# A change to a kernel

A Trainium2 kernel in raw Bass. Each change is traced through the code before it is run; then its result is given, and at the end why.

## The inputs

From the reference program:

~~~python
kernel_name = 'mk_xattn_ffn_d1_seqx_r2_273e36'
~~~

The reference program's inputs, by name, type and shape:

~~~text
x: float32 [4, 1024, 512]
ctx_1024: float32 [4, 1024, 512]
mask_Bx1xSxS2_bf1: bool [4, 1, 1024, 1024]
L0_xattn_w_q: float32 [512, 512]
L0_xattn_w_k: float32 [512, 512]
L0_xattn_w_v: float32 [512, 512]
L0_xattn_w_o: float32 [512, 512]
L0_xattn_rel_emb: float32 [2047, 16]
L0_ffn_w1: float32 [8, 512, 2048]
L0_ffn_b1: float32 [8, 2048]
L0_ffn_w2: float32 [8, 2048, 512]
L0_ffn_b2: float32 [8, 512]
~~~

## The kernel

This version passes the check below. Parts that the changes do not touch are left out, as marked.

~~~python
from contextlib import ExitStack
import concourse.bass as bass
from concourse import mybir
ALU = mybir.AluOpType
ACT = mybir.ActivationFunctionType
AXIS = mybir.AxisListType
F32 = mybir.dt.float32
F16 = mybir.dt.float16
BF16 = mybir.dt.bfloat16
I32 = mybir.dt.int32
U8 = mybir.dt.uint8
P = 128
DMA = 16
HI, LO = 0, 1
EPS = 1e-5
WEIGHT_SCALE = 64.0
OUT_SCALE = 16.0
SCORE_SCALE = 4.0
MASKED = -(2.0**100)
class Shapes:
    def __init__(self, x, rel_emb, w1):
        self.B, self.S, self.D = x.shape
        self.H = rel_emb.shape[1]
        self.DK = self.D // self.H
# ... lines 25 to 32 left out
        self.QT = self.S // P
# ... lines 34 to 37 left out
PASSES = [(HI, HI), (HI, LO), (LO, HI)]
def await_count(eng, signal, count):
    if not isinstance(count, int) or count > 0:
        eng.wait_ge(signal, count)
def settle(eng, gate):
    eng.sem_inc(gate, 1)
def project_phase(nc, s, io, scratch, keep):
    KT, TT, CH, D, NCH, QT = s.KT, s.TT, s.CH, s.D, s.NCH, s.QT
    with ExitStack() as ctx:
        sb = lambda name, shape, dt: ctx.enter_context(nc.sbuf_tensor(name, shape, dt))
        sem = lambda name: ctx.enter_context(nc.semaphore(name))
# ... lines 49 to 68 left out
        ps = ctx.enter_context(nc.psum_tensor("ps_project", [P, 8, 512], F32))
# ... lines 70 to 84 left out
        T_BANKS = M_BANKS = 4
        W_ITEMS = 4 * KT
        REL_ITEMS = s.REL // 512
        SETUP = W_ITEMS + REL_ITEMS
        assert SETUP % T_BANKS == 0
        T_CHUNK = 2 * KT
        M_CHUNK = 3 * TT
# ... lines 92 to 96 left out
        def wT_of(w, part):
            return keep["woT"][:, part] if w == 3 else wT[:, w, part]
        block = ctx.enter_context(nc.Block())
        @block.gpsimd
        def _(pool):
            ident, exchange, select = keep["ident"], keep["exchange"], keep["select"]
            pool.memset(ident[:], 0.0).then_inc(consts_ready, 1)
            pool.memset(exchange[:], 0.0).then_inc(consts_ready, 1)
            pool.memset(select[:], 1.0).then_inc(consts_ready, 1)
            pool.memset(minus_half[:], -0.5).then_inc(consts_ready, 1)
            await_count(pool, consts_ready, 4)
            pool.affine_select(out=ident[:], in_=ident[:], compare_op=ALU.not_equal, fill=1.0, base=0,
                               pattern=[[-1, P]], channel_multiplier=1).then_inc(consts_ready, 1)
            pool.affine_select(out=exchange[:], in_=exchange[:], compare_op=ALU.not_equal, fill=1.0,
                               base=-(P - 1), pattern=[[1, P]], channel_multiplier=1).then_inc(consts_ready, 1)
            pool.affine_select(out=select[:], in_=select[:], compare_op=ALU.is_equal, fill=0.0, base=0,
                               pattern=[[-1, 2], [-2, 4], [0, s.DK]], channel_multiplier=1).then_inc(consts_ready, 1)
            await_count(pool, consts_ready, 7)
            pool.tensor_copy(keep["exchange_b"][:], exchange[:]).then_inc(consts_ready, 1)
            def chunk(c):
                await_count(pool, x_normed, c * TT)
                pool.dma_start(x_in[:], x_rows[c]).then_inc(x_loaded, DMA)
                await_count(pool, mask_read, c)
                pool.dma_start(m_in[:], mask_rows[c]).then_inc(m_loaded, DMA)
                await_count(pool, moments_done, c + 1)
                settle(pool, pool_gate)
                pool.tensor_scalar(var_eps[:], moments[:, :, 1], 1.0, EPS, ALU.mult, ALU.add).then_inc(var_done, 1)
                await_count(pool, var_done, c + 1)
                pool.tensor_tensor(rstd[:], var_eps[:], minus_half[:], ALU.pow).then_inc(rstd_done, 1)
            chunk(0)
            with pool.Fori(1, NCH) as c:
                chunk(c)
        @block.scalar
        def _(act):
            for n in range(W_ITEMS):
                w, kt = n // KT, n % KT
                await_count(act, turned, n + 1)
                act.activation(wT_of(w, HI)[:, kt], ps[:, n % T_BANKS], ACT.Copy,
                               scale=WEIGHT_SCALE).then_inc(turned_hi, 1)
            for n in range(W_ITEMS, SETUP):
                await_count(act, turned, n + 1)
                act.activation(rel_rev[:, (n - W_ITEMS) * 512:(n - W_ITEMS + 1) * 512], ps[0:s.H, n % T_BANKS],
                               ACT.Copy, scale=SCORE_SCALE).then_inc(turned_hi, 1)
            await_count(act, b1_turned, 1)
            act.copy(keep["b1T"][:], ps[:, 4, 0:P]).then_inc(b1_kept, 1)
            def turned_high(c, dst, first):
                for kt in range(KT):
                    await_count(act, turned, SETUP + c * T_CHUNK + first + kt + 1)
                    act.copy(dst[:, HI, kt], ps[:, kt % T_BANKS]).then_inc(turned_hi, 1)
            def project_high(c, which):
                for j in range(TT):
                    item = which * TT + j
                    await_count(act, multiplied, c * M_CHUNK + item + 1)
                    bank = ps[:, 4 + item % M_BANKS]
                    if which == 1:
                        await_count(act, v_stored, c * TT * DMA)
                        act.activation(v_out[:, j], bank, ACT.Copy, scale=1 / WEIGHT_SCALE).then_inc(product_hi, 1)
                    else:
                        await_count(act, q_stored if which == 0 else k_stored, (c * TT if which == 0 else (c + 1) * TT) * DMA)
                        scale = 1 / WEIGHT_SCALE if which == 0 else SCORE_SCALE * s.DK**-0.5 / WEIGHT_SCALE
                        act.activation(qk_cut[:, j, HI], bank, ACT.Copy, scale=scale).then_inc(product_hi, 1)
            turned_high(0, cT, 0)
            turned_high(0, xT, KT)
            def chunk(c, more):
                project_high(c, 0)
                project_high(c, 1)
                if more:
                    turned_high(c + 1, cT, 0)
                project_high(c, 2)
                if more:
                    turned_high(c + 1, xT, KT)
            chunk(0, True)
            with act.Fori(1, NCH - 1) as c:
                chunk(c, True)
            chunk(NCH - 1, False)
        @block.vector
        def _(dve):
            dve.memset(rel_raw[:], 0.0).then_inc(rel_zeroed, 1)
            for n in range(W_ITEMS):
                w, kt = n // KT, n % KT
                await_count(dve, turned_hi, n + 1)
                dve.scalar_tensor_tensor(out=wT_of(w, LO)[:, kt], in0=ps[:, n % T_BANKS], scalar=WEIGHT_SCALE,
                                         in1=wT_of(w, HI)[:, kt], op0=ALU.mult, op1=ALU.subtract).then_inc(turned_lo, 1)
            def normalize(c):
                await_count(dve, x_loaded, (c + 1) * DMA)
                for t in range(TT):
                    dve.bn_stats(stats[:, t], x_in[:, t]).then_inc(stats_done, 1)
                await_count(dve, stats_done, (c + 1) * TT)
                settle(dve, dve_gate)
                for t in range(TT):
                    ins = dve.bn_aggr(moments[:, t], stats[:, t])
                ins.then_inc(moments_done, 1)
                await_count(dve, m_loaded, (c + 1) * DMA)
                dve.tensor_reduce(m_new[:], m_in[:], AXIS.XY, ALU.min).then_inc(mask_read, 1)
                await_count(dve, mask_read, c + 1)
                dve.tensor_tensor(m_min[:], m_min[:], m_new[:], ALU.min).then_inc(mask_min_done, 1)
                await_count(dve, mask_min_done, c + 2)
                await_count(dve, rstd_done, c + 1)
                if not isinstance(c, int):
                    await_count(dve, turned, SETUP + c * T_CHUNK)
                for t in range(TT):
                    dve.tensor_scalar(x_norm[:, t], x_in[:, t], moments[:, t, 0:1], rstd[:, t:t + 1],
                                      ALU.subtract, ALU.mult).then_inc(x_normed, 1)
            def turned_low(c, dst, first):
                for kt in range(KT):
                    await_count(dve, turned_hi, SETUP + c * T_CHUNK + first + kt + 1)
                    dve.tensor_tensor(dst[:, LO, kt], ps[:, kt % T_BANKS], dst[:, HI, kt],
                                      ALU.subtract).then_inc(turned_lo, 1)
            def project_low(c, which):
                for j in range(TT):
                    item = which * TT + j
                    await_count(dve, product_hi, c * M_CHUNK + item + 1)
                    scale = 1 / WEIGHT_SCALE if which == 0 else SCORE_SCALE * s.DK**-0.5 / WEIGHT_SCALE
                    dve.scalar_tensor_tensor(out=qk_cut[:, j, LO], in0=ps[:, 4 + item % M_BANKS], scalar=scale,
                                             in1=qk_cut[:, j, HI], op0=ALU.mult, op1=ALU.subtract).then_inc(product_lo, 1)
            dve.memset(m_min[:], 1.0).then_inc(mask_min_done, 1)
            await_count(dve, mask_min_done, 1)
            normalize(0)
            turned_low(0, cT, 0)
            turned_low(0, xT, KT)
            def chunk(c, more):
                if more:
                    normalize(c + 1)
                project_low(c, 0)
                if more:
                    turned_low(c + 1, cT, 0)
                project_low(c, 2)
                if more:
                    turned_low(c + 1, xT, KT)
            chunk(0, True)
            with dve.Fori(1, NCH - 1) as c:
                chunk(c, True)
            chunk(NCH - 1, False)
            await_count(dve, flag_turned, 1)
            dve.tensor_reduce(keep["all_kept"][:], ps[0:1, 0, 0:P], AXIS.X, ALU.min).then_inc(flag_kept, 1)
            await_count(dve, flag_kept, 1)
        @block.tensor
        def _(pe):
# ... lines 235 to 239 left out
            for n in range(SETUP):
# ... lines 241 to 245 left out
                for j in range(4):
# ... lines 247 to 249 left out
                    else:
                        z = (n - W_ITEMS) * 4 + j
                        ins = pe.transpose(ps[0:s.H, n % T_BANKS, j * P:(j + 1) * P],
                                           rel_raw[:, s.REL // P - 1 - z, :], exchange[:])
                ins.then_inc(turned, 1)
            def turn(c, src, perm, first):
                for kt in range(KT):
                    item = c * T_CHUNK + first + kt
                    await_count(pe, turned_hi, SETUP + item - T_BANKS + 1)
                    await_count(pe, turned_lo, W_ITEMS + item - T_BANKS + 1 if not (isinstance(c, int) and c == 0 and first == 0)
                               else W_ITEMS)
                    for t in range(TT):
                        ins = pe.transpose(ps[:, kt % T_BANKS, t * P:(t + 1) * P], src[:, t, kt * P:(kt + 1) * P], perm[:])
                    ins.then_inc(turned, 1)
            def turn_ctx(c):
                await_count(pe, c_loaded, (c + 1) * DMA)
                turn(c, c_in, ident, 0)
            def turn_x(c):
                await_count(pe, x_normed, (c + 1) * TT)
                turn(c, x_norm, exchange, KT)
# ... lines 270 to 278 left out
            def project_T(c, which, w, src):
                for j in range(TT):
# ... lines 281 to 283 left out
                    for n, (kt, a, b) in enumerate(steps):
                        ins = pe.matmul(bank, wT[:, w, a, kt, j * P:(j + 1) * P], src[:, b, kt],
                                        start=(n == 0), stop=(n == len(steps) - 1))
                    ins.then_inc(multiplied, 1)
            def project_v(c):
                for j in range(TT):
# ... lines 290 to 292 left out
                    for n, (kt, a, b) in enumerate(steps):
                        ins = pe.matmul(bank, cT[:, a, kt, j * P:(j + 1) * P], wT[:, 2, b, kt],
                                        start=(n == 0), stop=(n == len(steps) - 1))
                    ins.then_inc(multiplied, 1)
            def chunk(c, more):
                await_count(pe, turned_hi, SETUP + c * T_CHUNK + KT)
# ... lines 299 to 319 left out
        HEAD = s.DK * s.S
        half = s.S // CH
        def store_cut(sp, c, j, scratch_tensor):
            return sp.dma_start(
                bass.AP(scratch_tensor, (c // half) * (s.H * HEAD) + (c % half) * CH + j * s.HG * HEAD,
                        [[s.S, P], [s.NH * HEAD, 2], [1, CH]]), qk_cut[:, j])
        @block.sync
        def _(sp):
            for w in (1, 2, 0, 3):
                sp.dma_start(w_raw[:, w], weight_src[w].rearrange("(o p) i -> p o i", p=P)).then_inc(w_loaded, DMA)
            sp.dma_start(b1_raw[:], io["b1"].rearrange("e (f p) -> (e f) p", p=P)).then_inc(small_loaded, DMA)
            await_count(sp, rel_zeroed, 1)
            full = (s.REL // P - 1) * P
            sp.dma_start(rel_raw[:, 0:s.REL // P - 1, :],
                         io["rel_emb"][0:full, :].rearrange("(t p) h -> p t h", p=P)).then_inc(small_loaded, DMA)
            sp.dma_start(rel_raw[0:P - 1, s.REL // P - 1, :], io["rel_emb"][full:, :]).then_inc(small_loaded, DMA)
            sp.dma_start(c_in[:], ctx_rows[0]).then_inc(c_loaded, DMA)
            await_count(sp, turned_hi, SETUP)
            for b in range(s.B):
                sp.dma_start(scratch["rel"][b * s.H:(b + 1) * s.H, :], rel_rev[:]).then_inc(rel_rev_stored, DMA)
            def chunk(c, more):
                if more:
                    await_count(sp, turned, SETUP + c * T_CHUNK + KT)
                    sp.dma_start(c_in[:], ctx_rows[c + 1]).then_inc(c_loaded, DMA)
                for j in range(TT):
                    await_count(sp, product_lo, c * 2 * TT + j + 1)
                    store_cut(sp, c, j, scratch["k"]).then_inc(k_stored, DMA)
                for j in range(TT):
                    await_count(sp, product_hi, c * M_CHUNK + TT + j + 1)
                    sp.dma_start(
                        bass.AP(scratch["v"], (c // half) * (s.H * s.S * s.DK) + ((c % half) * CH + j * P) * s.DK,
                                [[s.DK, P], [s.S * s.DK, s.H], [1, s.DK]]), v_out[:, j]).then_inc(v_stored, DMA)
                for j in range(TT):
                    await_count(sp, product_lo, c * 2 * TT + TT + j + 1)
                    store_cut(sp, c, j, scratch["q"]).then_inc(q_stored, DMA)
            chunk(0, True)
            with sp.Fori(1, NCH - 1) as c:
                chunk(c, True)
            chunk(NCH - 1, False)
            await_count(sp, rel_rev_stored, s.B * DMA)
            for stored in (q_stored, k_stored, v_stored):
                await_count(sp, stored, NCH * TT * DMA)
def attend_phase(nc, s, io, scratch, keep):
    NH, S, QT, DK = s.NH, s.S, s.QT, s.DK
    LAG = 2
    HEAD = DK * S
    CHUNKS = 4
    QC = S // CHUNKS
    items, first_item = [], []
    for t in range(QT):
        first_item.append(len(items))
        items += [("half", t, 0), ("half", t, 1)]
        if t == 3:
            items.append(("sums", t, 0))
        if t == 5:
            items.append(("spread", t, 0))
    PER = len(items)
    T_BANKS = 3
    assert PER % T_BANKS == 0
    ACT_HALVES = {(t, 0) for t in range(QT)} | {(4, 1)}
    spread_idx = items.index(("spread", 5, 0))
    sums_idx = items.index(("sums", 3, 0))
    def item_exists_at(n, idx):
        return not isinstance(n, int) or item_exists(n, idx)
    def by_act(idx):
        kind, t, h = items[idx]
        return kind != "half" or (t, h) in ACT_HALVES
    def item_exists(n, idx):
        kind, t, _ = items[idx]
        behind = 1 if kind != "half" or t < LAG else 0
        return 0 <= n - behind < NH
    def count(n, idx, engine=None):
        def upto(m, k):
            return sum(1 for a in range(m + 1) for j in range(PER if a < m else k + 1)
                       if item_exists(a, j) and (engine is None or by_act(j) == (engine == "act")))
        if isinstance(n, int):
            while idx < 0:
                n, idx = n - 1, idx + PER
            return upto(n, idx)
        back = 0
        while idx < 0:
            back, idx = back + 1, idx + PER
        per = upto(4, idx) - upto(3, idx)
        return n * per + (upto(4 - back, idx) - 4 * per)
    def before_in_bank(n, idx):
        back = 0
        k = idx - T_BANKS
        while True:
            m, j = back, k
            while j < 0:
                m, j = m + 1, j + PER
            if not isinstance(n, int):
                return k
            if n - m < 0:
                return None
            if item_exists(n - m, j):
                return k
            k -= T_BANKS
    VALUES_NEXT = {4: [0], 5: [1], 6: [2], 7: [3]}
    VALUES_AFTER = {0: [4, 5], 1: [6, 7]}
    with ExitStack() as ctx:
        sb = lambda name, shape, dt: ctx.enter_context(nc.sbuf_tensor(name, shape, dt))
        sem = lambda name: ctx.enter_context(nc.semaphore(name))
        q_parts = sb("q_parts", [P, 2, S], F16)
        k_parts = sb("k_parts", [P, 2, S], F16)
        v_head = sb("v_head", [P, 2, QT, DK], F32)
        skew = sb("skew", [P, 2, s.SKEW], F32)
        biased = sb("biased", [P, 4, S], F32)
        neg_max = sb("neg_max", [P, 2 * QT], F32)
        probs = sb("probs", [P, 4, S], F32)
        row_sum = sb("row_sum", [P, 2, QT], F32)
        recip = sb("recip", [P, 2, QT], F32)
        recip_T = sb("recip_T", [QT, P], F32)
        spread = sb("spread", [P, 2, QC], F32)
        probs_T = sb("probs_T", [P, 2, QT, S], F32)
        o_head = sb("o_head", [P, 2, QC], F32)
        o_cut = sb("o_cut", [P, 2, 2, QC], F16)
        mask_u = sb("mask_u", [P, 2, S], U8)
        penalty = sb("penalty", [P, 2, S], BF16)
        ps = ctx.enter_context(nc.psum_tensor("ps_attend", [P, 8, 512], F32))
        values = ps[:, 7, 0:QC]
        pair = lambda name: [sem(f"{name}0"), sem(f"{name}1")]
        q_loaded, k_loaded, v_loaded, skew_loaded = pair("q_in"), pair("k_in"), pair("v_in"), pair("skew_in")
        scores_ready = sem("scores_ready")
        bias_done = sem("bias_done")
        probs_ready = sem("probs_ready")
        item_ready = sem("item_ready")
        read_act, read_dve = sem("read_act"), sem("read_dve")
        recip_done = sem("recip_done")
        values_ready = sem("values_ready")
        o_ready = sem("o_ready")
        o_high, o_low = sem("o_high"), sem("o_low")
        o_stored = pair("o_out")
        mask_in = pair("mask_in")
        penalty_ready = sem("penalty_ready")
        pool_gate, dve_gate = sem("pool_gate2"), sem("dve_gate2")
        def loops(eng, head, tail):
            for p in range(2):
                head(0, p)
            with eng.Fori(1, NH // 2) as i:
                for p in range(2):
                    head(i, p)
            if tail:
                for p in range(2):
                    head(NH // 2, p)
        def real(n, behind=0):
            return not isinstance(n, int) or 0 <= n - behind < NH
        def wait_read(pe, n, idx):
            prev = before_in_bank(n, idx)
            if prev is None:
                return
            engine = "act" if by_act(prev % PER) else "dve"
            await_count(pe, read_act if engine == "act" else read_dve, count(n, prev, engine))
        block = ctx.enter_context(nc.Block())
        @block.sync
        def _(sp):
            def head(i, p):
                n = i * 2 + p
                if real(n, 2):
                    await_count(sp, scores_ready, QT * n - QT)
                for r in range(2):
                    rows = slice(2 * DK * r, 2 * DK * (r + 1))
                    sp.dma_start(q_parts[rows, p], bass.AP(scratch["q"], n * HEAD, [[NH * HEAD, 2], [S, DK], [1, S]])
                                 ).then_inc(q_loaded[p], DMA)
                    sp.dma_start(k_parts[rows, p], bass.AP(scratch["k"], r * NH * HEAD + n * HEAD,
                                                           [[0, 2], [S, DK], [1, S]])).then_inc(k_loaded[p], DMA)
                if real(n, 2):
                    await_count(sp, bias_done, QT * n - QT)
                sp.dma_start(skew[:, p], bass.AP(scratch["rel"].tensor, n * s.REL + 1, [[1, P], [1, s.SKEW]])
                             ).then_inc(skew_loaded[p], DMA)
                if real(n, 2):
                    await_count(sp, values_ready, n - 1)
                sp.dma_start(v_head[:, p], bass.AP(scratch["v"], n * S * DK, [[DK, P], [P * DK, QT], [1, DK]])
                             ).then_inc(v_loaded[p], DMA)
            loops(sp, head, False)
        @block.gpsimd
        def _(pool):
            all_kept = pool.value_load(keep["all_kept"][0:1, 0:1])
            def store_head(i, p):
                m = i * 2 + p
                await_count(pool, o_ready, m + 1)
                if real(m, 2):
                    await_count(pool, o_stored[p], i * 2 * DMA)
                settle(pool, pool_gate)
                pool.tensor_copy(o_cut[:, p, HI], o_head[:, p]).then_inc(o_high, 1)
                await_count(pool, o_high, m + 1)
                pool.tensor_tensor(o_cut[:, p, LO], o_head[:, p], o_cut[:, p, HI], ALU.subtract).then_inc(o_low, 1)
                await_count(pool, o_low, m + 1)
                for part in (HI, LO):
                    pool.dma_start(bass.AP(scratch["o"], part * NH * HEAD + m * HEAD, [[QC, CHUNKS], [S, DK], [1, QC]]),
                                   o_cut[:, p, part]).then_inc(o_stored[p], DMA)
            def penalties(i, p, t):
                n = i * 2 + p
                slot = t % 2
                if real(n, 1) or t >= 2:
                    await_count(pool, scores_ready, QT * n + t - 1)
                rows = (n // s.H) * (S * S) + t * P * S
                pool.dma_start(mask_u[:, slot], bass.AP(io["mask"].tensor, rows, [[S, P], [1, S]])
                               ).then_inc(mask_in[slot], DMA)
                await_count(pool, mask_in[slot], (n * (QT // 2) + t // 2 + 1) * DMA)
                settle(pool, pool_gate)
                pool.tensor_scalar(penalty[:, slot], mask_u[:, slot], -MASKED, MASKED, ALU.mult, ALU.add
                                   ).then_inc(penalty_ready, 1)
            with pool.If(all_kept == 1):
                for p in range(2):
                    store_head(0, p)
                with pool.Fori(1, NH // 2) as i:
                    for p in range(2):
                        store_head(i, p)
            with pool.Else():
                def head(i, p):
                    for t in range(QT):
                        if real(i * 2 + p):
                            penalties(i, p, t)
                        if t == 5 and real(i * 2 + p, 2):
                            store_head(i - 1, p)
                loops(pool, head, True)
            for p in range(2):
                await_count(pool, o_stored[p], NH * DMA)
        @block.vector
        def _(dve):
            def head(i, p):
                n = i * 2 + p
                for t in range(QT):
                    if real(n):
                        if t == 0:
                            await_count(dve, skew_loaded[p], (i + 1) * DMA)
                        await_count(dve, scores_ready, QT * n + t + 1)
                        if real(n, 1) or t >= 4:
                            await_count(dve, probs_ready, QT * n + t - 3)
                        settle(dve, dve_gate)
                        col = p * QT + t
                        at = S - P - t * P
                        dve.tensor_tensor_reduce(
                            out=biased[:, t % 4], in0=ps[:, 2 * (t % 2):2 * (t % 2) + 2].rearrange("p b k -> p (b k)"),
                            in1=skew[:, p, at:at + S], scale=-1 / SCORE_SCALE, scalar=3e38, op0=ALU.add, op1=ALU.min,
                            accum_out=neg_max[:, col:col + 1]).then_inc(bias_done, 1)
                    if t == 2 and real(n, 1):
                        await_count(dve, probs_ready, QT * n)
                        dve.reciprocal(recip[:, 1 - p], row_sum[:, 1 - p]).then_inc(recip_done, 1)
                    for idx in range(first_item[t], PER if t == QT - 1 else first_item[t + 1]):
                        kind, _, h = items[idx]
                        if by_act(idx) or not item_exists_at(n, idx):
                            continue
                        m_par = p if t >= LAG else 1 - p
                        unit = (t - LAG) % QT
                        await_count(dve, item_ready, count(n, idx))
                        if unit == 0 and real(n, 2):
                            await_count(dve, values_ready, n - 1)
                        dve.tensor_copy(probs_T[:, m_par, 4 * h:4 * h + 4, unit * P:(unit + 1) * P],
                                        ps[:, 4 + idx % T_BANKS].rearrange("p (k q) -> p k q", q=P)
                                        ).then_inc(read_dve, 1)
                    if t == 2 and real(n, 2):
                        await_count(dve, values_ready, n - 1)
                        await_count(dve, read_act, count(n, spread_idx - PER, "act"))
                        if real(n, 3):
                            await_count(dve, o_low, n - 2)
                        dve.scalar_tensor_tensor(out=o_head[:, p], in0=values, scalar=OUT_SCALE, in1=spread[:, p],
                                                 op0=ALU.mult, op1=ALU.mult).then_inc(o_ready, 1)
            loops(dve, head, True)
        @block.scalar
        def _(act):
            def head(i, p):
                n = i * 2 + p
                for t in range(QT):
                    if real(n):
                        col = p * QT + t
                        await_count(act, bias_done, QT * n + t + 1)
                        if real(n, 1) or t >= 4:
                            last = first_item[(t - 2) % QT] + 1 - (PER if t < 2 else 0)
                            await_count(act, item_ready, count(n, last))
                        if t == 0 and real(n, 2):
                            await_count(act, recip_done, n - 1)
                        act.activation(probs[:, t % 4], biased[:, t % 4], ACT.Exp, bias=neg_max[:, col:col + 1],
                                       scale=-1.0, accum_out=row_sum[:, p, t:t + 1]).then_inc(probs_ready, 1)
                    for idx in range(first_item[t], PER if t == QT - 1 else first_item[t + 1]):
                        kind, _, h = items[idx]
                        if not by_act(idx) or not item_exists_at(n, idx):
                            continue
                        bank = ps[:, 4 + idx % T_BANKS]
                        await_count(act, item_ready, count(n, idx))
                        if kind == "half":
                            m_par = p if t >= LAG else 1 - p
                            unit = (t - LAG) % QT
                            if unit == 0 and real(n, 2):
                                await_count(act, values_ready, n - 1)
                            act.copy(probs_T[:, m_par, 4 * h:4 * h + 4, unit * P:(unit + 1) * P],
                                     bank.rearrange("p (k q) -> p k q", q=P)).then_inc(read_act, 1)
                        elif kind == "sums":
                            act.copy(recip_T[:], bank[0:QT, 0:P]).then_inc(read_act, 1)
                        else:
                            if real(n, 3):
                                await_count(act, o_ready, n - 2)
                            act.copy(spread[:, 1 - p], bank[:, 0:QC]).then_inc(read_act, 1)
            loops(act, head, True)
        @block.tensor
        def _(pe):
            exchange, exchange_b, select = keep["exchange"], keep["exchange_b"], keep["select"]
            all_kept = pe.value_load(keep["all_kept"][0:1, 0:1])
            def weighted_values(i_of, par, n, behind, kts):
                for kt in kts:
                    if kt == 0:
                        await_count(pe, v_loaded[par], (i_of + 1) * DMA)
                        for name, sem_ in (("act", read_act), ("dve", read_dve)):
                            await_count(pe, sem_, count(n, first_item[LAG] - 1, name))
                        if real(n, 2):
                            await_count(pe, o_ready, n - 1)
                    for c in range(CHUNKS):
                        ins = pe.matmul(values[c * DK:(c + 1) * DK], v_head[:, par, kt],
                                        probs_T[:, par, kt, c * QC:(c + 1) * QC],
                                        start=(kt == 0), stop=(kt == QT - 1))
                    if kt == QT - 1:
                        ins.then_inc(values_ready, 1)
            def head(i, p, masked):
                n = i * 2 + p
                for t in range(QT):
                    slot = t % 2
                    if real(n):
                        if t == 0:
                            await_count(pe, q_loaded[p], (i + 1) * 2 * DMA)
                            await_count(pe, k_loaded[p], (i + 1) * 2 * DMA)
                        if real(n, 1) or t >= 2:
                            await_count(pe, bias_done, QT * n + t - 1)
                        if masked:
                            await_count(pe, penalty_ready, QT * n + t + 1)
                        for k in range(S // 512):
                            bank = ps[:, 2 * slot + k]
                            ins = pe.matmul(bank, q_parts[:, p, t * P:(t + 1) * P],
                                            k_parts[:, p, k * 512:(k + 1) * 512], start=True, stop=not masked)
                            if masked:
                                ins = pe.matmul(bank, exchange_b[:], penalty[:, slot, k * 512:(k + 1) * 512],
                                                start=False, stop=True)
                        ins.then_inc(scores_ready, 1)
                    for idx in range(first_item[t], PER if t == QT - 1 else first_item[t + 1]):
                        kind, _, h = items[idx]
                        if not item_exists_at(n, idx):
                            continue
                        bank = ps[:, 4 + idx % T_BANKS]
                        wait_read(pe, n, idx)
                        if kind == "half":
                            if h == 0:
                                await_count(pe, probs_ready, QT * n + t - LAG + 1)
                            for k in range(4):
                                kt = 4 * h + k
                                ins = pe.transpose(bank[:, k * P:(k + 1) * P],
                                                   probs[:, (t - LAG) % 4, kt * P:(kt + 1) * P], exchange[:])
                        elif kind == "sums":
                            await_count(pe, recip_done, n)
                            ins = pe.transpose(bank[0:QT, 0:P], recip[:, 1 - p], exchange[:])
                        else:
                            await_count(pe, read_act, count(n, sums_idx, "act"))
                            for u in range(2):
                                ins = pe.matmul(bank[:, u * P:(u + 1) * P],
                                                select[:, u].rearrange("r c d -> r (c d)"), recip_T[:],
                                                start=True, stop=True)
                        ins.then_inc(item_ready, 1)
                    if t in VALUES_NEXT and real(n, 1):
                        weighted_values(i if p == 1 else i - 1, 1 - p, n, 1, VALUES_NEXT[t])
                    if t in VALUES_AFTER and real(n, 2):
                        weighted_values(i - 1, p, n, 2, VALUES_AFTER[t])
            with pe.If(all_kept == 1):
                loops(pe, lambda i, p: head(i, p, False), True)
            with pe.Else():
                loops(pe, lambda i, p: head(i, p, True), True)
def feed_phase(nc, s, io, scratch, keep):
    KT, TT, CH, D, FT, E = s.KT, s.TT, s.CH, s.D, s.FT, s.E
    PAIRS = FT // 2
    STAGES = 4
    half = s.S // CH
    with ExitStack() as ctx:
        sb = lambda name, shape, dt: ctx.enter_context(nc.sbuf_tensor(name, shape, dt))
        sem = lambda name: ctx.enter_context(nc.semaphore(name))
        w_raw = sb("ffn_raw", [P, STAGES, 2, 1024], F32)
        w1c = sb("w1_cut", [P, PAIRS, 2, KT, 2 * P], F16)
        w2c = sb("w2_cut", [P, PAIRS, 2, 2, D], F16)
# ... lines 695 to 709 left out
        ps = ctx.enter_context(nc.psum_tensor("ps_feed", [P, 8, 512], F32))
# ... lines 711 to 728 left out
        STEPS = FT + 2
        PROJECT_AT = {3: 0, 5: 1, 7: 2, 9: 3}
        NORM_AT = 12
        TURN_AT = {FT - 1: [0, 1], FT: [2, 3]}
        CUT_AT = {2 * k + 4: k for k in range(PAIRS - 1)}
# ... lines 734 to 741 left out
        def _(sp):
            def load_pair(e, k):
                slot = k % STAGES
                if not isinstance(e, int) or e > 0 or k >= STAGES:
                    done = (e * PAIRS + k - STAGES + 1) * 2
                    await_count(sp, w_high, done)
                    await_count(sp, w_low, done)
                sp.dma_start(w_raw[:, slot, 0].rearrange("p (k f) -> p k f", k=KT),
                             bass.AP(io["w1"].tensor, e * D * s.F + k * 2 * P, [[s.F, P], [P * s.F, KT], [1, 2 * P]])
                             ).then_inc(raw_loaded[slot], DMA)
                sp.dma_start(w_raw[:, slot, 1].rearrange("p (f d) -> p f d", f=2),
                             bass.AP(io["w2"].tensor, e * D * s.F + k * 2 * P * D, [[D, P], [P * D, 2], [1, D]])
                             ).then_inc(raw_loaded[slot], DMA)
            for k in range(PAIRS):
                load_pair(0, k)
            with sp.Fori(1, E) as e:
                for k in range(PAIRS):
                    load_pair(e, k)
        @block.gpsimd
        def _(pool):
            pool.memset(minus_half[:], -0.5).then_inc(half_ready, 1)
            await_count(pool, half_ready, 1)
            load_tokens(pool, 0)
            def rstd_of(e):
                await_count(pool, moments_done, e + 1)
                settle(pool, pool_gate)
                pool.tensor_scalar(var_eps[:], moments[:, :, 1], 1.0, EPS, ALU.mult, ALU.add).then_inc(var_done, 1)
                await_count(pool, var_done, e + 1)
                pool.tensor_tensor(rstd[:], var_eps[:], minus_half[:], ALU.pow).then_inc(rstd_done, 1)
            def load_b2(e):
                await_count(pool, x_cur_done, e * TT)
                pool.dma_start(b2_row[:], bass.AP(io["b2"].tensor, e * D, [[0, P], [1, D]])).then_inc(b2_loaded, DMA)
            def load_next(e):
                await_count(pool, projected, e * TT)
                await_count(pool, x_new_done, e * TT)
                load_tokens(pool, e)
            def store(e):
                await_count(pool, y_done, (e + 1) * TT)
                pool.dma_start(out_rows[e], y_out[:]).then_inc(y_stored, DMA)
            load_b2(0)
            rstd_of(0)
            load_next(1)
            load_b2(1)
            rstd_of(1)
            with pool.Fori(1, E - 1) as e:
                load_next(e + 1)
                store(e - 1)
                load_b2(e + 1)
                rstd_of(e + 1)
            store(E - 2)
            store(E - 1)
            await_count(pool, y_stored, E * DMA)
        @block.scalar
        def _(act):
            def cut_high(e, k):
                slot = k % STAGES
                await_count(act, raw_loaded[slot], (e * (PAIRS // STAGES) + k // STAGES + 1) * 2 * DMA)
                if not isinstance(e, int) or e > 0:
                    await_count(act, slice_used, (e - 1) * FT + 2 * k + 2)
                act.activation(w1c[:, k, HI], w_raw[:, slot, 0].rearrange("p (k f) -> p k f", k=KT), ACT.Copy,
                               scale=WEIGHT_SCALE).then_inc(w_high, 1)
                act.activation(w2c[:, k, HI], w_raw[:, slot, 1].rearrange("p (f d) -> p f d", f=2), ACT.Copy,
                               scale=WEIGHT_SCALE).then_inc(w_high, 1)
            def turned_high(e, kt):
                await_count(act, turned, e * KT + kt + 1)
                act.copy(xT[:, HI, kt], ps[:, 6 + kt % 2]).then_inc(turned_hi, 1)
            def frame(e, more):
                for f in range(STEPS):
                    if f < FT:
                        await_count(act, hidden_ready, e * FT + f + 1)
                        if f >= 4:
                            await_count(act, h_low, e * FT + f - 3)
                        else:
                            await_count(act, h_low, e * FT)
                        bias = keep["b1T"][:, bass.ds(e * FT + f, 1)]
                        act.activation(hidden[:, f % 4], ps[:, 4 + f % 2], ACT.Gelu_apprx_tanh, bias=bias,
                                       scale=1 / WEIGHT_SCALE).then_inc(gelu_done, 1)
                    if f == 1:
                        cut_high(e, PAIRS - 1)
                    if more and f in CUT_AT:
                        cut_high(e + 1, CUT_AT[f])
                    if more and f in TURN_AT:
                        for kt in TURN_AT[f]:
                            turned_high(e + 1, kt)
            for k in range(PAIRS - 1):
                cut_high(0, k)
            for kt in range(KT):
                turned_high(0, kt)
            frame(0, True)
            with act.Fori(1, E - 1) as e:
                frame(e, True)
            frame(E - 1, False)
        @block.vector
        def _(dve):
# ... lines 836 to 846 left out
            def residual(e, t):
# ... lines 848 to 850 left out
                dve.scalar_tensor_tensor(out=x_new[:, t], in0=ps[:, 6 + t % 2], scalar=1 / (WEIGHT_SCALE * OUT_SCALE),
                                         in1=x_in[:, t], op0=ALU.mult, op1=ALU.add).then_inc(x_new_done, 1)
                await_count(dve, x_new_done, e * TT + t + 1)
                dve.bn_stats(stats[:, t], x_new[:, t]).then_inc(stats_done, 1)
            def aggregate(e):
                await_count(dve, stats_done, (e + 1) * TT)
                settle(dve, dve_gate)
                for t in range(TT):
                    ins = dve.bn_aggr(moments[:, t], stats[:, t])
                ins.then_inc(moments_done, 1)
            def normalize(e):
                await_count(dve, rstd_done, e + 1)
                for t in range(TT):
                    dve.tensor_scalar(x_norm[:, t], x_new[:, t], moments[:, t, 0:1], rstd[:, t:t + 1],
                                      ALU.subtract, ALU.mult).then_inc(normed, 1)
            def turned_low(e, kt):
                await_count(dve, turned_hi, e * KT + kt + 1)
                dve.tensor_tensor(xT[:, LO, kt], ps[:, 6 + kt % 2], xT[:, HI, kt], ALU.subtract).then_inc(turned_lo, 1)
            def add_b2(e):
                await_count(dve, b2_loaded, (e + 1) * DMA)
                await_count(dve, y_done, e * TT)
                for t in range(TT):
                    dve.tensor_tensor(x_cur[:, t], x_new[:, t], b2_row[:], ALU.add).then_inc(x_cur_done, 1)
            def output(e):
# ... lines 875 to 877 left out
                for t in range(TT):
                    dve.scalar_tensor_tensor(out=y_out[:, t], in0=ps[:, t], scalar=1 / WEIGHT_SCALE, in1=x_cur[:, t],
                                             op0=ALU.mult, op1=ALU.add).then_inc(y_done, 1)
            def frame(e, more):
                for f in range(STEPS):
# ... lines 883 to 922 left out
        def _(pe):
            woT, ident = keep["woT"], keep["ident"]
            last_pass = len(PASSES) - 1
            def project(e, t):
# ... lines 927 to 933 left out
                for n, (kt, a, b) in enumerate(steps):
                    ins = pe.matmul(ps[:, 6 + t % 2], o_in[:, a, kt, t * P:(t + 1) * P], woT[:, b, kt],
                                    start=(n == 0), stop=(n == len(steps) - 1))
                ins.then_inc(projected, 1)
            def turn(e, kt):
                if kt == 0:
# ... lines 940 to 944 left out
                for t in range(TT):
                    ins = pe.transpose(ps[:, 6 + kt % 2, t * P:(t + 1) * P], x_norm[:, t, kt * P:(kt + 1) * P], ident[:])
                ins.then_inc(turned, 1)
            def first(e, f):
                if f == 0:
                    await_count(pe, turned_lo, (e + 1) * KT)
                if f % 2 == 0:
                    await_count(pe, w_low, (e * PAIRS + f // 2 + 1) * 2)
                await_count(pe, gelu_done, e * FT + (f - 1 if f >= 2 else 0))
                steps = [(kt, a, b) for kt in range(KT) for a, b in PASSES]
                for n, (kt, a, b) in enumerate(steps):
                    ins = pe.matmul(ps[:, 4 + f % 2], w1c[:, f // 2, a, kt, (f % 2) * P:(f % 2 + 1) * P], xT[:, b, kt],
                                    start=(n == 0), stop=(n == len(steps) - 1))
                ins.then_inc(hidden_ready, 1)
            def second(e, f):
                await_count(pe, h_low, e * FT + f + 1)
                if f == 0:
                    await_count(pe, y_done, e * TT)
                for t in range(TT):
                    for n, (a, b) in enumerate(PASSES):
                        ins = pe.matmul(ps[:, t], h_cut[:, f % 4, a, t * P:(t + 1) * P], w2c[:, f // 2, b, f % 2],
                                        start=(f == 0 and n == 0), stop=(f == FT - 1 and n == last_pass))
                ins.then_inc(slice_used, 1)
            def frame(e, more):
                for f in range(STEPS):
# ... lines 970 to 986 left out
def build(nc, io):
    s = Shapes(io["x"], io["rel_emb"], io["w1"])
    scratch = {
        "q": nc.dram_tensor("q_scratch", [2, s.NH * s.DK, s.S], F16),
        "k": nc.dram_tensor("k_scratch", [2, s.NH * s.DK, s.S], F16),
        "v": nc.dram_tensor("v_scratch", [s.NH, s.S, s.DK], F32),
        "o": nc.dram_tensor("o_scratch", [2, s.NH * s.DK, s.S], F16),
        "rel": nc.dram_tensor("rel_scratch", [s.NH, s.REL], F32).ap(),
    }
    with ExitStack() as ctx:
        sb = lambda name, shape, dt: ctx.enter_context(nc.sbuf_tensor(name, shape, dt))
# ... lines 998 to 1009 left out
_NAMES = {
# ... lines 1011 to 1014 left out
def kernel(**inputs):
# ... lines 1016 to 1020 left out
    for short, name in _NAMES.items():
# ... lines 1022 to 1025 left out
        io[short] = nc.dram_tensor(f"in_{short}", a.shape, mybir.dt.from_np(a.dtype), kind="ExternalInput").ap()
    io["out"] = nc.dram_tensor("out_0", inputs["x"].shape, F32, kind="ExternalOutput").ap()
# ... lines 1028 to 1031 left out
~~~

## The check

Each version is built for the chip and then run in the instruction-level simulator with its race detector on. The run must end, and the outputs must be finite and agree with the reference within bounds. A version can fail by a data race, a semaphore race, a deadlock, NaN or inf, wrong values, a read of memory that it has not written, or a refusal by the build. The simulator fills memory that was never written with NaN and refuses most reads of bytes that still belong to an earlier tile.

## Change 1, to the kernel above

~~~diff
--- before.py
+++ after.py
@@ -361,7 +361,7 @@
                 await_count(sp, stored, NCH * TT * DMA)
 def attend_phase(nc, s, io, scratch, keep):
     NH, S, QT, DK = s.NH, s.S, s.QT, s.DK
-    LAG = 2
+    LAG = 3
     HEAD = DK * S
     CHUNKS = 4
     QC = S // CHUNKS
@@ -415,8 +415,8 @@
             if item_exists(n - m, j):
                 return k
             k -= T_BANKS
-    VALUES_NEXT = {4: [0], 5: [1], 6: [2], 7: [3]}
-    VALUES_AFTER = {0: [4, 5], 1: [6, 7]}
+    VALUES_NEXT = {t: t - LAG for t in range(LAG, QT)}
+    VALUES_AFTER = {t: QT - LAG + t for t in range(LAG)}
     with ExitStack() as ctx:
         sb = lambda name, shape, dt: ctx.enter_context(nc.sbuf_tensor(name, shape, dt))
         sem = lambda name: ctx.enter_context(nc.semaphore(name))
@@ -437,7 +437,7 @@
         mask_u = sb("mask_u", [P, 2, S], U8)
         penalty = sb("penalty", [P, 2, S], BF16)
         ps = ctx.enter_context(nc.psum_tensor("ps_attend", [P, 8, 512], F32))
-        values = ps[:, 7, 0:QC]
+        values = ps[:, 7, 0:2 * QC].rearrange("p (m q) -> p m q", m=2)
         pair = lambda name: [sem(f"{name}0"), sem(f"{name}1")]
         q_loaded, k_loaded, v_loaded, skew_loaded = pair("q_in"), pair("k_in"), pair("v_in"), pair("skew_in")
         scores_ready = sem("scores_ready")
@@ -448,7 +448,8 @@
         recip_done = sem("recip_done")
         values_ready = sem("values_ready")
         o_ready = sem("o_ready")
-        o_high, o_low = sem("o_high"), sem("o_low")
+        o_low = sem("o_low")
+        o_high = sem("o_high")
         o_stored = pair("o_out")
         mask_in = pair("mask_in")
         penalty_ready = sem("penalty_ready")
@@ -495,16 +496,17 @@
         @block.gpsimd
         def _(pool):
             all_kept = pool.value_load(keep["all_kept"][0:1, 0:1])
-            def store_head(i, p):
+            pool.sem_inc(o_low, 1)
+            def store_head(i, p, wait_stored):
                 m = i * 2 + p
-                await_count(pool, o_ready, m + 1)
-                if real(m, 2):
+                await_count(pool, o_ready, m + 2)
+                if wait_stored and real(m, 2):
                     await_count(pool, o_stored[p], i * 2 * DMA)
                 settle(pool, pool_gate)
                 pool.tensor_copy(o_cut[:, p, HI], o_head[:, p]).then_inc(o_high, 1)
                 await_count(pool, o_high, m + 1)
                 pool.tensor_tensor(o_cut[:, p, LO], o_head[:, p], o_cut[:, p, HI], ALU.subtract).then_inc(o_low, 1)
-                await_count(pool, o_low, m + 1)
+                await_count(pool, o_low, m + 2)
                 for part in (HI, LO):
                     pool.dma_start(bass.AP(scratch["o"], part * NH * HEAD + m * HEAD, [[QC, CHUNKS], [S, DK], [1, QC]]),
                                    o_cut[:, p, part]).then_inc(o_stored[p], DMA)
@@ -522,22 +524,25 @@
                                    ).then_inc(penalty_ready, 1)
             with pool.If(all_kept == 1):
                 for p in range(2):
-                    store_head(0, p)
+                    store_head(0, p, True)
                 with pool.Fori(1, NH // 2) as i:
                     for p in range(2):
-                        store_head(i, p)
+                        store_head(i, p, True)
             with pool.Else():
                 def head(i, p):
                     for t in range(QT):
                         if real(i * 2 + p):
                             penalties(i, p, t)
                         if t == 5 and real(i * 2 + p, 2):
-                            store_head(i - 1, p)
+                            store_head(i - 1, p, False)
+                        if t == QT - 1 and real(i * 2 + p, 2):
+                            await_count(pool, o_stored[p], i * 2 * DMA)
                 loops(pool, head, True)
             for p in range(2):
                 await_count(pool, o_stored[p], NH * DMA)
         @block.vector
         def _(dve):
+            dve.sem_inc(o_ready, 1)
             def head(i, p):
                 n = i * 2 + p
                 for t in range(QT):
@@ -569,12 +574,11 @@
                         dve.tensor_copy(probs_T[:, m_par, 4 * h:4 * h + 4, unit * P:(unit + 1) * P],
                                         ps[:, 4 + idx % T_BANKS].rearrange("p (k q) -> p k q", q=P)
                                         ).then_inc(read_dve, 1)
-                    if t == 2 and real(n, 2):
+                    if t == 4 and real(n, 2):
                         await_count(dve, values_ready, n - 1)
                         await_count(dve, read_act, count(n, spread_idx - PER, "act"))
-                        if real(n, 3):
-                            await_count(dve, o_low, n - 2)
-                        dve.scalar_tensor_tensor(out=o_head[:, p], in0=values, scalar=OUT_SCALE, in1=spread[:, p],
+                        await_count(dve, o_low, n - 1)
+                        dve.scalar_tensor_tensor(out=o_head[:, p], in0=values[:, p], scalar=OUT_SCALE, in1=spread[:, p],
                                                  op0=ALU.mult, op1=ALU.mult).then_inc(o_ready, 1)
             loops(dve, head, True)
         @block.scalar
@@ -582,16 +586,17 @@
             def head(i, p):
                 n = i * 2 + p
                 for t in range(QT):
-                    if real(n):
-                        col = p * QT + t
-                        await_count(act, bias_done, QT * n + t + 1)
-                        if real(n, 1) or t >= 4:
+                    if real(n, 1 if t == 0 else 0):
+                        unit, par = (t - 1) % QT, p if t > 0 else 1 - p
+                        col = par * QT + unit
+                        await_count(act, bias_done, QT * n + t)
+                        if real(n, 1) or t >= 5:
                             last = first_item[(t - 2) % QT] + 1 - (PER if t < 2 else 0)
                             await_count(act, item_ready, count(n, last))
-                        if t == 0 and real(n, 2):
+                        if t == 1 and real(n, 2):
                             await_count(act, recip_done, n - 1)
-                        act.activation(probs[:, t % 4], biased[:, t % 4], ACT.Exp, bias=neg_max[:, col:col + 1],
-                                       scale=-1.0, accum_out=row_sum[:, p, t:t + 1]).then_inc(probs_ready, 1)
+                        act.activation(probs[:, unit % 4], biased[:, unit % 4], ACT.Exp, bias=neg_max[:, col:col + 1],
+                                       scale=-1.0, accum_out=row_sum[:, par, unit:unit + 1]).then_inc(probs_ready, 1)
                     for idx in range(first_item[t], PER if t == QT - 1 else first_item[t + 1]):
                         kind, _, h = items[idx]
                         if not by_act(idx) or not item_exists_at(n, idx):
@@ -608,28 +613,27 @@
                         elif kind == "sums":
                             act.copy(recip_T[:], bank[0:QT, 0:P]).then_inc(read_act, 1)
                         else:
-                            if real(n, 3):
-                                await_count(act, o_ready, n - 2)
+                            if real(n, 2):
+                                await_count(act, o_ready, n - 1)
                             act.copy(spread[:, 1 - p], bank[:, 0:QC]).then_inc(read_act, 1)
             loops(act, head, True)
         @block.tensor
         def _(pe):
             exchange, exchange_b, select = keep["exchange"], keep["exchange_b"], keep["select"]
             all_kept = pe.value_load(keep["all_kept"][0:1, 0:1])
-            def weighted_values(i_of, par, n, behind, kts):
-                for kt in kts:
-                    if kt == 0:
-                        await_count(pe, v_loaded[par], (i_of + 1) * DMA)
-                        for name, sem_ in (("act", read_act), ("dve", read_dve)):
-                            await_count(pe, sem_, count(n, first_item[LAG] - 1, name))
-                        if real(n, 2):
-                            await_count(pe, o_ready, n - 1)
-                    for c in range(CHUNKS):
-                        ins = pe.matmul(values[c * DK:(c + 1) * DK], v_head[:, par, kt],
-                                        probs_T[:, par, kt, c * QC:(c + 1) * QC],
-                                        start=(kt == 0), stop=(kt == QT - 1))
-                    if kt == QT - 1:
-                        ins.then_inc(values_ready, 1)
+            def weighted_values(i_of, par, n, kt):
+                if kt == 0:
+                    await_count(pe, v_loaded[par], (i_of + 1) * DMA)
+                    for name, sem_ in (("act", read_act), ("dve", read_dve)):
+                        await_count(pe, sem_, count(n, first_item[LAG] - 1, name))
+                    if real(n, 2):
+                        await_count(pe, o_ready, n - 1)
+                for c in range(CHUNKS):
+                    ins = pe.matmul(values[c * DK:(c + 1) * DK, par], v_head[:, par, kt],
+                                    probs_T[:, par, kt, c * QC:(c + 1) * QC],
+                                    start=(kt == 0), stop=(kt == QT - 1))
+                if kt == QT - 1:
+                    ins.then_inc(values_ready, 1)
             def head(i, p, masked):
                 n = i * 2 + p
                 for t in range(QT):
@@ -674,9 +678,9 @@
                                                 start=True, stop=True)
                         ins.then_inc(item_ready, 1)
                     if t in VALUES_NEXT and real(n, 1):
-                        weighted_values(i if p == 1 else i - 1, 1 - p, n, 1, VALUES_NEXT[t])
+                        weighted_values(i if p == 1 else i - 1, 1 - p, n, VALUES_NEXT[t])
                     if t in VALUES_AFTER and real(n, 2):
-                        weighted_values(i - 1, p, n, 2, VALUES_AFTER[t])
+                        weighted_values(i - 1, p, n, VALUES_AFTER[t])
             with pe.If(all_kept == 1):
                 loops(pe, lambda i, p: head(i, p, False), True)
             with pe.Else():
~~~

### Trace

1. The diff, hunk by hunk.
 - `LAG` goes from 2 to 3. It feeds `item_exists`, `m_par`, `unit` and the probs slots.
 - `VALUES_NEXT` and `VALUES_AFTER` become t-to-single-kt maps.
 - `values` becomes `ps[:, 7, 0:2 * QC]`, split as `p m q`: two halves of bank 7.
 - The semaphores `o_low` and `o_high` are declared in swapped order.
 - Pool adds `pool.sem_inc(o_low, 1)`. `store_head` gets shifted counts and a `wait_stored` flag, and a late `o_stored` wait is added at t = QT-1.
 - Vector adds `dve.sem_inc(o_ready, 1)`. The head output moves from t = 2 to t = 4, reads `values[:, p]`, and its `o_low` wait becomes n-1.
 - Scalar's exp at t now handles unit t-1, and the spread copy's wait becomes `o_ready >= n - 1`.
 - Tensor's `weighted_values` takes one kt and writes `values[..., par]`. Its wait text `o_ready, n - 1` is unchanged.

2. Sizes. The code implies S = 1024: `4 * h + k` covers 8 key tiles, and `QT` is 8 through `VALUES_AFTER`'s old 7. So QC = 256, and CHUNKS·DK fills 128 partitions with DK = 32. PER = 16 + 2 = 18, divisible by 3. The new `values` is 512 fp32 = 2 KiB, exactly bank 7. Each matmul output is 32 partitions by 256 columns inside one bank, which is legal.

3. Value maps. t = 3..7 gives kt 0..4 for head n-1, and t = 0..2 gives kt 5..7 for head n-2. Head m therefore runs from (m+1, 3) to (m+2, 2), and head m+1 starts at (m+2, 3). Do two accumulation groups interleave in bank 7, so that one `start` clears the other's bits? No: the groups follow one another on the tensor queue. The `start` of head m+1 clears bits over head m's columns, but by the Trainium skill's page on PSUM only bits go and the data stays.

4. Exp shift. At (n, t) unit t-1 waits `bias_done >= QT*n + t`, which is exactly that unit's bias. At t = 0 it is unit 7 of head n-1, with `par = 1 - p`. For n = 0, t = 0, `real(0, 1)` is false; at the tail n = NH only t = 0 runs. Heads times 8 exps are all issued.

5. Probs slots. Unit u = t-1 reuses the slot of u-4 = t-5, transposed at t-5+3 = t-2. The wait names `first_item[(t - 2) % QT] + 1`, the second half of t-2. For n = 0 the guard `t >= 5` starts at unit 4, which is right. At t = 0 the index falls back by PER to t = 6 of the previous head, which transposes unit 3, and unit 7 shares slot 3. This matches.

6. Row sums. Unit 0 of head n overwrites parity p at t = 1 and waits `recip_done >= n - 1`, the reciprocal of head n-2. DVE's reciprocal at t = 2 waits `probs_ready >= QT*n`, whose last exp is issued at ACT's t = 0. Closed.

7. `biased`: DVE at t waits `probs_ready >= QT*n + t - 3`, so exp of unit t-4 is done before its slot is rewritten. PE's transposes at t wait `QT*n + t - 2`, unit t-3. ACT issues that exp at t-2, so no cycle forms there.

8. `probs_T`: unit 0 is written at t = 3 and waits `values_ready >= n - 1`. Head n-2's kt = 7 is issued by PE at t = 2 of head n, so the wait can be met and parity p is free. PE's kt = 0 read at t = 3 waits for all copies up to `first_item[3] - 1`, which completes head n-1.

9. Shifted counts on Pool. Head m's output raises `o_ready` from m+1 to m+2, and `store_head` waits m+2: exact. `o_low` after head m is m+2. DVE writing head n-2 waits `o_low >= n - 1`, meaning heads through n-3, more than the n-4 that `o_head[:, p]` needs. In Pool's `Else` arm n-3 is stored at t = 5 of head n-1, so it is reachable there; the `If` arm stores head by head as `o_ready` rises.

10. `o_cut` reuse with `wait_stored` False: the wait at t = 7 is `o_stored[p] >= i*2*DMA`. After `store_head(i - 1, p)` exactly 2i DMAs were issued on that semaphore, so the full total is awaited before the next same-parity write. Closed.

11. Spread copy: at (n, 5) ACT writes head n-1's slot, last used by head n-3. `o_ready >= n - 1` with the offset means heads 0..n-3 are read. Exact. Both `sem_inc` lines precede every completion increment of the same engine, so the counts are unambiguous.

12. Now PE's `await_count(pe, o_ready, n - 1)` at kt = 0. Before, with no offset, it meant heads 0..n-2 had been read out of bank 7. With the initial 1, it means heads 0..n-3 only. Take n = 2: the wait is for 1, met by `dve.sem_inc(o_ready, 1)` alone. PE then starts head 1 in `values[:, 1]` while head 0 in `values[:, 0]` has not been read.

13. Do other waits order that read against PE's writes? DVE's read at (2, 4) follows `scores_ready >= QT*2 + 5`. PE issues that score after kt = 0 at t = 3, and matmuls complete in order, so kt = 0 precedes the read. But kt = 1 comes at t = 4 after the scores. PE's waits there are `wait_read` on older items, `probs_ready >= 18`, and nothing from DVE's t = 4 output. At t = 5 PE needs `bias_done >= 20`, units 0..3, which DVE issued before the read; kt = 2 is thus also free. Nothing on PE waits for the increment to 2 until head 3's kt = 0.

14. So `scalar_tensor_tensor(... in0=values[:, p] ...)` reads bank 7 on all 128 partitions while PE writes the other 256 columns of bank 7 in the same four quadrants. Do disjoint columns excuse it? The Trainium skill's PSUM page says a TensorE write and a VectorE access to one bank and quadrant collide even at disjoint columns, and that guarding must be by bank × quadrant. The bytes are double-buffered; the bank is not.

15. The schedule makes overlap likely: DVE's bias over 1024 fp32 columns at t = 4 precedes the read, while PE issues kt = 1 and soon kt = 2. The pattern recurs for every later head.

16. Weighing. Slots, counts, accumulation and progress all close; no deadlock, refusal or unwritten read was found. The one opening is bank 7: PE's value matmuls and DVE's output read are unordered from n = 2 on. The bytes differ, so a detector that looked only at bytes would let it through; that is the main doubt. The forecast is a PSUM bank conflict between TensorE and VectorE, reported as a data race.

Verdict before the run: it fails with a data race (chance of passing: 25 in 100).

### Result

The version failed with a data race.

~~~text
PsumBankConflict: PSUM bank conflict (core 0): DVE READ(ps_attend) and the earlier PE WRITE(ps_attend) both use PSUM bank 7, partitions 0-31, and nothing orders them: the earlier instruction is PE instruction #1717 and engine DVE is only synchronized with PE instructions through #1708.
Prior Instruction I-3171 :  PE Matmult out=[dt.float32@ps_attend_set+3840:[[4096, 32], [1, 256]]] in=[dt.float32@probs_T_set+9216:[[16384, 128], [1, 256]], dt.float32@v_head_set+288:[[512, 128], [1, 32]]] start_tensor_calc=False stop_tensor_calc=False tile_size=(128, 32) tile_position=(0, 0) 
Current Instruction I-2344 : DVE TensorScalarPtr wait:S[o_low]>=R[DVE_tmp_2327] out=[dt.float32@o_head_set:[[512, 128], [1, 256]]] in=[dt.float32@ps_attend_set+3584:[[4096, 128], [1, 256]], 16, dt.float32@spread_set:[[512, 128], [1, 256]]] op0=AluOpType.mult reverse0=False op1=AluOpType.mult reverse1=False apply_transpose=False is_tensor_scalar_addr=False is_scalar_tensor_tensor=True is_tensor_tensor_scan=False negate_second_output=False  update:S[o_ready]++1
~~~

## Trying a fix

Steps 12 to 14 found this: the write at +3840 is head n-1's kt = 1, the read at +3584 is head n-2's half of bank 7. PE needs `o_ready >= n`; DVE must raise it at t = 3, since t = 4 would deadlock against the later scores.

~~~diff
--- before.py
+++ after.py
@@ -575,5 +575,5 @@
                                         ps[:, 4 + idx % T_BANKS].rearrange("p (k q) -> p k q", q=P)
                                         ).then_inc(read_dve, 1)
-                    if t == 4 and real(n, 2):
+                    if t == 3 and real(n, 2):
                         await_count(dve, values_ready, n - 1)
                         await_count(dve, read_act, count(n, spread_idx - PER, "act"))
@@ -628,5 +628,5 @@
                         await_count(pe, sem_, count(n, first_item[LAG] - 1, name))
                     if real(n, 2):
-                        await_count(pe, o_ready, n - 1)
+                        await_count(pe, o_ready, n)
                 for c in range(CHUNKS):
                     ins = pe.matmul(values[c * DK:(c + 1) * DK, par], v_head[:, par, kt],
~~~

With the initial 1, `o_ready >= n` means that heads 0..n-2 are read before head n-1's `start`; `values_ready` orders the other side, at the tail too. DVE's t = 3 needs only scores and items that PE issues before kt = 0, so no cycle forms. LAG, both halves and the shifted counts stay. The new risk is a missed circular wait, or a fault that the early stop hid in later heads or the left-out lines; both look small. Chance of passing: 85 in 100.

The patched version passed the check.

The run confirms that the check passes with the read at t = 3 and `o_ready` awaited to n; it was not run on a chip. This cures the fault. Given up: the read at t = 4 and its overlap with head n-1's first matmuls, so the two halves bring no overlap now. The forecast's "needs only scores and items" is false: DVE also awaits `probs_ready`, `values_ready`, `read_act` and `o_low`, none of which needs head n-1's kt = 0. Its "must raise it at t = 3" is too strict as well: by the printed waits t = 3 is the latest place, and t = 2, where the read stood before the change, also comes before the later scores.

## Why change 1 failed

The rule comes from the Trainium skill's page on PSUM, and the check applies the same one: two engines on one bank and quadrant must be ordered, even on disjoint columns.

Before the change the same wait, without the starting count, covered heads 0..n-2, so every read of bank 7 came before the next head's first matmul.

A chip would be harmed when the accesses overlap: by that page, colliding reads mostly return wrong data and raise `PSUM_COLLISION`.

The trace in hindsight. Step 13 decided it, with step 12's recount of the offset: it left kt = 1 at t = 4 unordered with the DVE read, and step 14 applied the bank rule. The result settles the doubt in step 16: between two engines in PSUM the detector judges by bank and quadrant, not by bytes.

One overstatement, step 15: "The pattern recurs for every later head". At n = NH + 1 the read of the last head meets no value matmul, since `real(n, 1)` is false there.

Step 13 misnames one wait: `o_ready` reaching 2 is awaited at n = 3, t = 3, where PE starts head 2, not head 3. It also misses that at t = 6 `wait_read` for the second half waits on `read_dve` of item (5, 1), a copy that DVE issues after the t = 4 read, so while n is below NH only kt = 1 and kt = 2 were open. At n = NH its `scores_ready` argument fails, because `real(n)` is false and DVE skips that wait: there every value matmul of head NH-1 was open, kt = 0 included, since the item at t = 6 does not exist there either. The patched version orders that case too, since PE waits for the read itself.

Among the counts that recompute are `probs_ready >= 18`, `bias_done >= 20` and the `o_low` and `o_stored` totals. No step rested on left-out lines.

To carry over. When a semaphore is given a starting count, recount every wait on it, those left untouched included. When a PSUM buffer is doubled by columns inside one bank, the two halves still need ordering between engines, because the collision goes by bank and quadrant.
